# A change to a kernel

A Trainium2 kernel in Tile for eight cores. Each change is traced through the code before it is run; then its result is given, and at the end why.

## The inputs

From the reference program:

~~~python
kernel_name = 'mk_xattn_seq_d1_seqx_r4_dbc7b7'
~~~

The reference program's inputs, by name, type and shape, before any split over the cores:

~~~text
x: bfloat16 [16, 128, 320]
ctx_2048: bfloat16 [16, 128, 512]
L0_xattn_to_q_w: bfloat16 [320, 320]
L0_xattn_to_k_w: bfloat16 [512, 320]
L0_xattn_to_v_w: bfloat16 [512, 320]
L0_xattn_to_k_object_w: bfloat16 [512, 320]
L0_xattn_to_v_object_w: bfloat16 [512, 320]
L0_xattn_to_k_others_w: bfloat16 [512, 320]
L0_xattn_to_v_others_w: bfloat16 [512, 320]
L0_xattn_to_k_ip_w: bfloat16 [512, 320]
L0_xattn_to_v_ip_w: bfloat16 [512, 320]
L0_xattn_to_out_w: bfloat16 [320, 320]
L0_xattn_to_out_b: bfloat16 [320]
~~~

## The kernel

This version passes the check below.

~~~python
import concourse.bass as bass
from concourse import mybir
from concourse.libnrt import (
    PhysicalAddress,
    get_dma_mask_from_physical,
    logical_to_physical_core_id,
)
BF = mybir.dt.bfloat16
F32 = mybir.dt.float32
I32 = mybir.dt.int32
U32 = mybir.dt.uint32
AF = mybir.ActivationFunctionType
ALU = mybir.AluOpType
AX = mybir.AxisListType
ET = mybir.EngineType
ALL = [list(range(8))]
MESH = ("core_a", "core_b", "hbm")
SAFE = -1.0
LO = [0, 77, 120, 124, 128]
SMALL = ["L0_xattn_to_k_object_w", "L0_xattn_to_k_others_w",
         "L0_xattn_to_v_object_w", "L0_xattn_to_v_others_w"]
def _tiles():
    out = []
    for g in (0, 1):
        out.append([[(j, 2 * g + ii, e, 8 * j + 2 * (2 * g + ii) + e, 4 * j + 2 * ii + e)
                     for j in (0, 1) for e in (0, 1)] for ii in (0, 1)])
    out.append([[(2, 2 + ii, e, 16 + 2 * ii + e, 2 * ii + e) for e in (0, 1)] for ii in (0, 1)])
    return out
TILES = _tiles()
def input_shard_spec():
    spec = {"x": (MESH, None, None)}
    for n in SMALL:
        spec[n] = (None, MESH)
    return spec
def kernel(tc, ins, outs):
    nc = tc.nc
    out = outs[0]
    x, ctx = ins["x"], ins["ctx_2048"]
    W = {k: ins["L0_xattn_" + k] for k in
         ("to_q_w", "to_k_w", "to_v_w", "to_k_ip_w", "to_v_ip_w", "to_out_w", "to_out_b")}
    with tc.manual_schedule(), \
            tc.tile_pool(name="c", bufs=1) as cp, \
            tc.tile_pool(name="z", bufs=1, space=bass.MemoryType.PSUM) as zp:
        T = lambda name, shape, dt=BF: cp.tile([128] + shape, dt, name=name)
        pairs = [zp.tile([128, 2, 512], F32, name="pair%d" % i) for i in range(4)]
        B = [pairs[i // 2][:, i % 2] for i in range(8)]
        def ring(ids):
            turn = [0]
            def take(shape, dt=F32):
                ap = B[ids[turn[0] % len(ids)]]
                turn[0] += 1
                if dt is not F32:
                    ap = ap.bitcast(dt)
                n = 1
                for d in shape:
                    n *= d
                ap = ap[:, 0:n]
                if len(shape) > 1:
                    names = "abc"[:len(shape)]
                    ap = ap.rearrange("p (%s) -> p %s" % (" ".join(names), " ".join(names)),
                                      **dict(zip(names, shape)))
                return ap
            return take
        S, O, M = ring([0, 1, 2, 3]), ring([4, 5]), ring([6, 7])
        ctxs = T("ctxs", [512])
        nc.scalar.dma_start(out=ctxs[:], in_=ctx[:, 77:85, :])
        wsm = T("wsm", [4, 4, 40])
        for m, n in enumerate(SMALL):
            [nc.sync, nc.scalar][m % 2].dma_start(out=wsm[:, m], in_=ins[n].rearrange("(p j) d -> p j d", j=4))
        pid = nc.sync.partition_id()
        ct = T("ct", [2, 512])
        nc.sync.dma_start(out=ct[:], in_=ctx[bass.ds(pid * 2, 2), :, :].rearrange("b t c -> t b c"))
        xs = T("xs", [2, 320])
        nc.scalar.dma_start(out=xs[:], in_=x.rearrange("b t c -> t b c"))
        wq = cp.tile([80, 4, 320], BF, name="wq")
        nc.scalar.dma_start(out=wq[:], in_=W["to_q_w"].rearrange("(p j) d -> p j d", j=4))
        wkt, wki, wvt, wvi = [T(n, [4, 320]) for n in ("to_k_w", "to_k_ip_w", "to_v_w", "to_v_ip_w")]
        def loadw(t, name):
            nc.sync.dma_start(out=t[:], in_=W[name].rearrange("(p j) d -> p j d", j=4))
        loadw(wkt, "to_k_w")
        loadw(wki, "to_k_ip_w")
        warm = T("warm", [1], F32)
        nc.gpsimd.memset(warm[:], 0.0)
        pmf = T("pmf", [128], I32)
        nc.gpsimd.iota(pmf[:], [[-1, 128]], base=0, channel_multiplier=1)
        nc.scalar.activation(warm[:], warm[:], AF.Exp)
        wz = T("wz", [512])
        nc.vector.memset(wz[:].bitcast(U32), 0)
        wps = M([512])
        def spin(n, cols=512):
            for _ in range(n):
                nc.tensor.matmul(wps[:, 0:cols], wz[:, 0:128], wz[:, 0:cols], start=True, stop=True)
        kvs = T("kvs", [2, 2, 320])
        nc.vector.memset(kvs[:].rearrange("p a b c -> p (a b c)").bitcast(U32), 0)
        ident = T("ident", [128])
        nc.vector.tensor_scalar(ident[:], pmf[:], 0, None, op0=ALU.is_equal)
        pidx = pmf[:, 0:1]
        pb = T("pb", [2], I32)
        nc.vector.tensor_scalar(pb[:, 0:1], pidx, 4, None, op0=ALU.bitwise_and)
        nc.vector.tensor_scalar(pb[:, 1:2], pidx, 16, None, op0=ALU.bitwise_and)
        msk = T("msk", [4], F32)
        nc.vector.tensor_scalar(msk[:, 0:1], pb[:, 0:1], 0, None, op0=ALU.is_equal)
        nc.vector.tensor_scalar(msk[:, 1:2], pb[:, 0:1], 4, None, op0=ALU.is_equal)
        nc.vector.tensor_scalar(msk[:, 2:3], pb[:, 1:2], 0, None, op0=ALU.is_equal)
        nc.vector.tensor_scalar(msk[:, 3:4], pb[:, 1:2], 16, None, op0=ALU.is_equal)
        cti = T("cti", [4, 2, 128])
        nc.vector.memset(cti[:].rearrange("p a b c -> p (a b c)").bitcast(U32), 0)
        vb = T("vb", [2, 20, 68])
        nc.vector.memset(vb[:].rearrange("p a b c -> p (a b c)").bitcast(U32), 0)
        vseg = vb[:, :, :, 0:64].rearrange("p b h (s d) -> p b h s d", d=16)
        on = T("on", [2, 3, 4, 128])
        nc.gpsimd.memset(on[:, :, 2, :, 64:128], 0.0)
        ot = T("ot", [2, 3, 128])
        nc.gpsimd.memset(ot[64:128, :, 2], 1.0)
        gat = T("gat", [8, 2, 320])
        ctsT = T("ctsT", [4, 128])
        ctT = T("ctT", [4, 2, 77])
        xt = cp.tile([80, 4, 2, 128], BF, name="xt")
        fidx = T("fidx", [128], I32)
        nc.gpsimd.iota(fidx[:], [[1, 128]], base=0, channel_multiplier=0)
        ones = T("ones", [128])
        nc.gpsimd.memset(ones[:], 1.0)
        si = T("si", [6], I32)
        nc.gpsimd.iota(si[:], [[-4, 6]], base=128, channel_multiplier=1)
        spin(5)
        tp = O([4, 128], BF)
        for j in range(4):
            nc.tensor.transpose(tp[:, j], ctxs[:, j::4], ident[:])
        nc.vector.tensor_copy(ctsT[:], tp[:])
        ge = T("ge", [5], F32)
        for s, lo in enumerate(LO):
            nc.vector.tensor_scalar(ge[:, s:s + 1], pidx, lo, None, op0=ALU.is_ge)
        seg = T("seg", [4], F32)
        nc.vector.tensor_tensor(seg[:], ge[:, 0:4], ge[:, 1:5], op=ALU.subtract)
        nc.vector.tensor_copy(vb[:].rearrange("p b h c -> p (b h) c")[:, :, 64:68],
                              seg[:].unsqueeze(1).broadcast_to([128, 40, 4]))
        hp = T("hp", [129], I32)
        nc.vector.tensor_scalar(hp[:, 0:128], fidx[:], 4, None, op0=ALU.logical_shift_right)
        nc.vector.tensor_scalar(hp[:, 128:129], pidx, 4, None, op0=ALU.logical_shift_right)
        hpf = T("hpf", [1], F32)
        nc.vector.tensor_copy(hpf[:], hp[:, 128:129])
        blk = T("blk", [128])
        nc.vector.tensor_scalar(blk[:], hp[:, 0:128], hpf[:], None, op0=ALU.is_equal)
        spin(2)
        sp = O([4, 40])
        for j in range(4):
            nc.tensor.matmul(sp[:], ctsT[:, j], wsm[:, :, j], start=j == 0, stop=j == 3)
        stmp = T("stmp", [2, 40], F32)
        ssb = T("ssb", [2, 40])
        nc.vector.tensor_scalar(stmp[:], sp[:, 0::2], msk[:, 0:1], None, op0=ALU.mult)
        nc.vector.scalar_tensor_tensor(ssb[:], sp[:, 1::2], msk[:, 1:2], stmp[:],
                                       op0=ALU.mult, op1=ALU.add)
        with tc.collective(replica_groups=ALL, shared_outs=[kvs[:]], sems=1) as cc:
            tot = 0
            for w in (0, 1):
                tot += cc.remote_dma_broadcast_einops(
                    kvs[120:128, w].rearrange("q b (R d) -> q b R d", R=8), ssb[:, w],
                    remote_sem=cc.sems[0], rearrange="R (S b q) d -> S q b R d",
                    sizes={"b": 2, "q": 8})
            cc.wait_inc(cc.sems[0], tot, acquire=[kvs[:]])
        nc.vector.tensor_copy(wvt[:, 0, 0:1], ssb[:, 0, 0:1])
        loadw(wvt, "to_v_w")
        loadw(wvi, "to_v_ip_w")
        wo = T("wo", [3, 320])
        for j in (0, 1):
            nc.sync.dma_start(out=wo[64 * j:64 * j + 64, 0:2],
                              in_=W["to_out_w"][128 * j:128 * j + 128].rearrange("(g r) c -> r g c", g=2))
        nc.sync.dma_start(out=wo[0:64, 2], in_=W["to_out_w"][256:320])
        nc.sync.dma_start(out=wo[64:65, 2], in_=W["to_out_b"][:].unsqueeze(0))
        for b in (0, 1):
            xp = S([4, 128], BF)
            for j in range(4):
                nc.tensor.transpose(xp[0:80, j], xs[:, b, j::4], ident[:])
            nc.scalar.copy(xt[:, :, b], xp[0:80])
        spin(1)
        for b in (0, 1):
            tp = S([4, 128], BF)
            for j in range(4):
                nc.tensor.transpose(tp[:, j], ct[:, b, j::4], ident[:])
            nc.vector.tensor_copy(ctT[:, :, b], tp[:, :, 0:77])
            nc.scalar.copy(cti[:, :, b, 77:120], tp[:, :, 85:128])
        qT = T("qT", [3, 2, 128])
        amax = T("amax", [6], F32)
        kT = T("kT", [3, 2, 128])
        ke = [[T("ke%d%d" % (j, e), [2, 128]) for e in (0, 1)] for j in range(3)]
        for j in range(3):
            lo = min(128 * j, 192)
            qp = [O, O, M][j]([2, 128])
            for c in range(4):
                nc.tensor.matmul(qp[:], wq[:, c, lo:lo + 128], xt[:, c], start=c == 0, stop=c == 3)
            nc.scalar.copy(qT[:, j], qp[:])
            nc.vector.tensor_reduce(amax[:, j:j + 1], qT[:, j], axis=AX.XY, op=ALU.max, apply_absolute_value=True)
        kps = [S([2, 128]) for j in range(3)]
        for w, rhs, lo_, hi_ in ((wkt, ctT[:], 0, 77), (wki, cti[:, :, :, 77:120], 77, 120)):
            for j in range(3):
                lo = min(128 * j, 192)
                for c in range(4):
                    nc.tensor.matmul(kps[j][:, :, lo_:hi_], w[:, c, lo:lo + 128], rhs[:, c],
                                     start=c == 0, stop=c == 3)
        for j in range(3):
            lo = min(128 * j, 192)
            for b in (0, 1):
                nc.tensor.matmul(kps[j][:, b, 120:128], kvs[:, 0, b, lo:lo + 128], ident[:, 120:128],
                                 start=True, stop=True)
            nc.scalar.copy(kT[:, j], kps[j][:])
            if j < 2:
                for e in (0, 1):
                    nc.vector.tensor_scalar(ke[j][e][:], kT[:, j], msk[:, 2 + e:3 + e], None, op0=ALU.mult)
        def vproj(s, b, bank, between=lambda: None):
            m = 77 if s == 0 else 128
            vp = bank[:, 0:320].rearrange("p (a b) -> p a b", a=20)
            for c in range(4):
                nc.tensor.matmul(vp[0:m], [ctT, cti][s][:, c, b, 0:m], [wvt, wvi][s][:, c],
                                 start=c == 0, stop=c == 3)
                between()
            return vseg[0:m, b, :, s], vp[0:m]
        steps = [(b, g) for b in (0, 1) for g in range(3)]
        st = {}
        osb = T("osb", [2, 320])
        def scores(n, pair, shift=None):
            b, g = steps[n]
            st[n] = [pairs[pair][:, ii].rearrange("p (k q) -> p k q", q=128) for ii in (0, 1)]
            for k in range(len(TILES[g][0])):
                for ii in (0, 1):
                    j, i, e, h, slot = TILES[g][ii][k]
                    r = slice(32 * i, 32 * i + 32)
                    nc.tensor.matmul(st[n][ii][:, k], ke[j][e][r, b], qT[r, j, b], start=True, stop=shift is None)
                    if shift is not None:
                        nc.tensor.matmul(st[n][ii][:, k], shift[0][r, 2 * j + e], shift[1][r, b],
                                         start=False, stop=True)
                yield
        pt = [T("pt%d" % n, [2, 4, 128]) for n in range(6)]
        rl = [T("rl%d" % n, [8, 4], F32) for n in range(6)]
        def expo(n):
            m = len(TILES[steps[n][1]][0])
            for ii in (0, 1):
                nc.scalar.activation(pt[n][:, ii, 0:m], st[n][ii][:, 0:m], AF.Exp, scale=0.25)
        om = {}
        def omat(n, pair):
            b, g = steps[n]
            om[n] = pairs[pair][:].rearrange("p a (h c) -> p (a h) c", c=128)
            for ii in (0, 1):
                for k, (j, i, e, h, slot) in enumerate(TILES[g][ii]):
                    nc.tensor.matmul(om[n][:, slot, 0:68], pt[n][:, ii, k], vb[:, b, h], start=True, stop=True)
        def recip(n):
            m = 2 * len(TILES[steps[n][1]][0])
            nc.vector.reciprocal(rl[n][:, 0:m], om[n][:, 0:m, 64:68])
        def norm(n):
            b, g = steps[n]
            m = 2 * len(TILES[g][0])
            nc.vector.tensor_tensor(
                on[:, b, g, :, 0:16 * m].rearrange("p s (h d) -> p h s d", d=16),
                om[n][:, 0:m, 0:64].rearrange("p h (s d) -> p h s d", d=16),
                rl[n][:, 0:m].unsqueeze(3).broadcast_to([128, m, 4, 16]), op=ALU.mult)
        def comb(ns, bank):
            op = bank.rearrange("p (g t) -> p g t", t=128)
            for n in ns:
                b, g = steps[n]
                for s in range(4):
                    nc.tensor.matmul(op[:, g], on[:, b, g, s], ident[:], start=s == 0, stop=s == 3)
            return b, op
        def trans(b_op, gs):
            b, op = b_op
            m = 64 if 2 in gs else 128
            nc.scalar.copy(ot[0:m, b, gs[0]:gs[-1] + 1], op[0:m, gs[0]:gs[-1] + 1])
        fp = {}
        def proj(b, g, pair, evac=(nc.vector.tensor_copy, nc.scalar.copy)):
            if g < 0:
                fp[b] = [pairs[pair][:, c, 0:160] for c in (0, 1)]
            for c in (0, 1):
                cs = slice(160 * c, 160 * c + 160)
                if g < 0:
                    nc.tensor.matmul(fp[b][c], ident[:], xs[:, b, cs], start=True, stop=False)
                    continue
                m = 128 if g < 2 else 65
                nc.tensor.matmul(fp[b][c], ot[0:m, b, g], wo[0:m, g, cs], start=False, stop=g == 2)
                if g == 2:
                    evac[c](osb[:, b, cs], fp[b][c])
        for b in (0, 1):
            for s in (2, 3):
                nc.gpsimd.tensor_scalar(vseg[96:128, b, :, s],
                                        kvs[96:128, 1, b].rearrange("p (h d) -> p h d", d=16),
                                        seg[96:128, s:s + 1], None, op0=ALU.mult)
        def maxima(b):
            negm = T("negm%d" % b, [4, 8, 4])
            nc.vector.memset(negm[:], 0.0)
            for banks in TILES:
                for heads in banks:
                    sq = S([4, 128])
                    for k, (j, i, e, h, slot) in enumerate(heads):
                        r = slice(32 * i, 32 * i + 32)
                        nc.tensor.matmul(sq[:, k], qT[r, j, b], ke[j][e][r, b], start=True, stop=True)
                    n, i, t = len(heads), heads[0][1], 2 * heads[0][0]
                    for s in range(4):
                        nc.vector.tensor_reduce(negm[:, i, t:t + n, s], sq[:, 0:n, LO[s]:LO[s + 1]],
                                                axis=AX.X, op=ALU.max, negate=True)
            tp = M([128], BF)
            nc.tensor.transpose(tp[:], negm[:].rearrange("p i s t -> p (i s t)"), ident[:])
            nc.vector.tensor_copy(negT[:, b], tp[:])
        def run(*gens):
            gens = list(gens)
            while gens:
                gens = [g for g in gens if next(g, run) is not run]
        def exact():
            sm = T("sm", [6], I32)
            nc.vector.tensor_scalar(sm[:], si[:], 31, None, op0=ALU.bitwise_and)
            ind = T("ind", [6, 128])
            for s in range(4):
                nc.vector.tensor_scalar(ind[:, :, LO[s]:LO[s + 1]],
                                        sm[:].unsqueeze(2).broadcast_to([128, 6, LO[s + 1] - LO[s]]),
                                        s, None, op0=ALU.is_equal)
            for b in (0, 1):
                maxima(b)
                for g in range(3):
                    n = 3 * b + g
                    run(scores(n, 1, (ind, negT)))
                    expo(n)
                    omat(n, 2)
                    recip(n)
                    norm(n)
                    trans(comb([n], B[6]), [g])
                for g in range(-1, 3):
                    proj(b, g, 0)
        negT = T("negT", [2, 128])
        def send(cc):
            for arm in tc.SwitchCoreId([ET.Pool], n=128):
                rank = arm.logical % 8
                phys = lambda r: logical_to_physical_core_id(arm.logical - rank + r, arm.node_id_4)
                dst = phys(0)
                pa_ = PhysicalAddress.from_phys(dst, node_id=arm.node_id_4)
                if rank:
                    cc.rebase()
                for b in (0, 1):
                    if rank:
                        cc.remote_dma(gat[:, rank, b], osb[:, b], remote_sem=cc.sems[2 * b + rank // 4],
                                      dma_engine_mask=get_dma_mask_from_physical(phys(rank), dst),
                                      pid=pa_.pnc, routing_id=pa_.rid)
        def receive(cc):
            for arm in tc.SwitchCoreId([ET.Pool], n=128):
                rank = arm.logical % 8
                phys = lambda r: logical_to_physical_core_id(arm.logical - rank + r, arm.node_id_4)
                dst = phys(0)
                if rank == 0:
                    cc.wait_entry_barrier(synchronizes=[gat[:]])
                    for b in (0, 1):
                        for f, ranks in enumerate((range(1, 4), range(4, 8))):
                            n = sum(bin(get_dma_mask_from_physical(phys(r), dst)).count("1") for r in ranks)
                            cc.wait_inc(cc.sems[2 * b + f], n, acquire=[gat[:, ranks[0]:ranks[-1] + 1, b]])
        ok, cnti, aprod = T("ok", [3]), T("cnti", [1], I32), T("aprod", [3])
        def kmax(j):
            nc.vector.tensor_reduce(amax[:, 3 + j:4 + j], kT[:, j], axis=AX.XY, op=ALU.max, apply_absolute_value=True)
        bnd, cnt = B[6][:, 80:83], B[6][:, 84:85]
        def bound():
            nc.tensor.matmul(bnd, blk[:], aprod[:], start=True, stop=True)
        def within():
            nc.vector.tensor_scalar(ok[:], bnd, 4.0 * SAFE, None, op0=ALU.is_le)
        def count():
            for j in range(3):
                nc.tensor.matmul(cnt, ones[:], ok[:, j:j + 1], start=j == 0, stop=j == 2)
        def counted():
            nc.vector.tensor_copy(cnti[:], cnt)
        def main(cc):
            V, A = nc.vector.tensor_copy, nc.scalar.copy
            vt0 = vproj(0, 0, B[4])
            A(*vt0)
            s0 = scores(0, 0)
            vt1 = vproj(0, 1, B[5], lambda: next(s0, 0))
            run(s0)
            expo(0)
            for e in (0, 1):
                nc.vector.tensor_scalar(ke[2][e][:], kT[:, 2], msk[:, 2 + e:3 + e], None, op0=ALU.mult)
            V(*vt1)
            run(scores(1, 1))
            expo(1)
            vi0 = vproj(1, 0, B[6])
            V(*vi0)
            kmax(0)
            kmax(1)
            omat(0, 2)
            recip(0)
            run(scores(2, 0))
            expo(2)
            kmax(2)
            norm(0)
            nc.vector.tensor_tensor(aprod[:], amax[:, 0:3], amax[:, 3:6], op=ALU.mult)
            run(scores(3, 1))
            expo(3)
            omat(1, 3)
            bound()
            recip(1)
            within()
            norm(1)
            run(scores(4, 0))
            vi1 = vproj(1, 1, B[5])
            A(*vi1)
            expo(4)
            omat(2, 2)
            recip(2)
            norm(2)
            run(scores(5, 1))
            omat(3, 3)
            count()
            recip(3)
            counted()
            norm(3)
            c0 = comb([0, 1, 2], B[0])
            trans(c0, [0, 1])
            expo(5)
            trans(c0, [2])
            omat(4, 2)
            recip(4)
            safe = nc.values_load(cnti[0:1, 0:1], engines=(ET.PE, ET.Activation, ET.DVE, ET.Pool),
                                  min_val=0, max_val=384,
                                  skip_runtime_bounds_check_because="only compared with 384")
            omat(5, 3)
            recip(5)
            norm(4)
            for g in range(-1, 3):
                proj(0, g, 1, (A, A))
            with tc.If(safe == 384, preferred_fallthrough_block=True) as cmp:
                norm(5)
                c1 = comb([3, 4], B[0])
                trans(c1, [0, 1])
                proj(1, -1, 2)
                c1 = comb([5], B[1])
                trans(c1, [2])
                proj(1, 0, 2)
                proj(1, 1, 2)
                proj(1, 2, 2)
                send(cc)
            with cmp.Else():
                exact()
                send(cc)
            receive(cc)
        with tc.collective(replica_groups=ALL, shared_outs=[gat[:]], sems=4) as cc:
            main(cc)
        ov = out[:, :, :].rearrange("(r b) t c -> b t r c", b=2)
        with tc.If(pid == 0):
            for lo, hi in ((1, 4), (4, 8)):
                nc.sync.dma_start(out=ov[0][:, lo:hi], in_=gat[:, lo:hi, 0])
            for b in (0, 1):
                nc.sync.dma_start(out=ov[b][:, 0], in_=osb[:, b])
            for lo, hi in ((1, 4), (4, 8)):
                nc.sync.dma_start(out=ov[1][:, lo:hi], in_=gat[:, lo:hi, 1])
~~~

## The check

Each version is built for the chip and then run in the instruction-level simulator with its race detector on. The run must end, and the outputs must be finite and agree with the reference within bounds. A version can fail by a data race, a semaphore race, a deadlock, NaN or inf, wrong values, a read of memory that it has not written, or a refusal by the build. The simulator fills memory that was never written with NaN and refuses most reads of bytes that still belong to an earlier tile. Tile gives a tile its slot at its first write; tiles of one tag take their slots in the order in which the code first writes them, while other ready work may be reordered; a deadlock over slots is found when the kernel is built. The race detector takes semaphore waits and drains, with what follows from them, as order. Queue order serves between TensorE's matmuls and transposes, except in the row-tile case below; on another engine it does not order a compute instruction's write after an earlier compute instruction's read, whatever the distance. It also counts as data races, when nothing orders them, two engines on one PSUM bank and 32-partition quadrant, reads included; two matmuls from different row tiles of one tiling mode into one bank and quadrant; and two Pool instructions in which different Q7 cores both read or both write the same 16 partitions, the cores being counted from each operand's start partition. A wait on an engine's compute instruction covers its earlier compute instructions. Most reads of SBUF or PSUM bytes last written under another tensor's name are refused, padding included.

## Change 1, to the kernel above

~~~diff
--- before.py
+++ after.py
@@ -19,14 +19,13 @@
 LO = [0, 77, 120, 124, 128]
 SMALL = ["L0_xattn_to_k_object_w", "L0_xattn_to_k_others_w",
          "L0_xattn_to_v_object_w", "L0_xattn_to_v_others_w"]
-def _tiles():
-    out = []
-    for g in (0, 1):
-        out.append([[(j, 2 * g + ii, e, 8 * j + 2 * (2 * g + ii) + e, 4 * j + 2 * ii + e)
-                     for j in (0, 1) for e in (0, 1)] for ii in (0, 1)])
-    out.append([[(2, 2 + ii, e, 16 + 2 * ii + e, 2 * ii + e) for e in (0, 1)] for ii in (0, 1)])
-    return out
-TILES = _tiles()
+def _head(h):
+    return min(h // 8, 2), h % 8 // 2 + 2 * (h // 16), h % 2, h
+HEADS = [[[0, 1, 4, 5], [2, 3, 6]], [[8, 9, 12, 13], [10, 11, 7]], [[14, 16, 18], [17, 15, 19]]]
+TILES = [[[_head(h) for h in bank] for bank in tile] for tile in HEADS]
+FIRST, SIZE = [0, 7, 14], [7, 7, 6]
+ROWS = [[_head(h) for h in range(20) if _head(h)[1] == i and _head(h)[0] in js]
+        for i in range(4) for js in ((0, 1), (2,)) if i > 1 or js == (0, 1)]
 def input_shard_spec():
     spec = {"x": (MESH, None, None)}
     for n in SMALL:
@@ -42,8 +41,7 @@
             tc.tile_pool(name="c", bufs=1) as cp, \
             tc.tile_pool(name="z", bufs=1, space=bass.MemoryType.PSUM) as zp:
         T = lambda name, shape, dt=BF: cp.tile([128] + shape, dt, name=name)
-        pairs = [zp.tile([128, 2, 512], F32, name="pair%d" % i) for i in range(4)]
-        B = [pairs[i // 2][:, i % 2] for i in range(8)]
+        B = [zp.tile([128, 512], F32, name="bank%d" % i)[:] for i in range(8)]
         def ring(ids):
             turn = [0]
             def take(shape, dt=F32):
@@ -109,9 +107,8 @@
         nc.vector.memset(vb[:].rearrange("p a b c -> p (a b c)").bitcast(U32), 0)
         vseg = vb[:, :, :, 0:64].rearrange("p b h (s d) -> p b h s d", d=16)
         on = T("on", [2, 3, 4, 128])
-        nc.gpsimd.memset(on[:, :, 2, :, 64:128], 0.0)
         ot = T("ot", [2, 3, 128])
-        nc.gpsimd.memset(ot[64:128, :, 2], 1.0)
+        nc.gpsimd.memset(ot[96:128, :, 2], 1.0)
         gat = T("gat", [8, 2, 320])
         ctsT = T("ctsT", [4, 128])
         ctT = T("ctT", [4, 2, 77])
@@ -162,11 +159,9 @@
         loadw(wvt, "to_v_w")
         loadw(wvi, "to_v_ip_w")
         wo = T("wo", [3, 320])
-        for j in (0, 1):
-            nc.sync.dma_start(out=wo[64 * j:64 * j + 64, 0:2],
-                              in_=W["to_out_w"][128 * j:128 * j + 128].rearrange("(g r) c -> r g c", g=2))
-        nc.sync.dma_start(out=wo[0:64, 2], in_=W["to_out_w"][256:320])
-        nc.sync.dma_start(out=wo[64:65, 2], in_=W["to_out_b"][:].unsqueeze(0))
+        nc.sync.dma_start(out=wo[0:112, 0:2], in_=W["to_out_w"][0:224].rearrange("(g r) c -> r g c", g=2))
+        nc.sync.dma_start(out=wo[0:96, 2], in_=W["to_out_w"][224:320])
+        nc.sync.dma_start(out=wo[96:97, 2], in_=W["to_out_b"][:].unsqueeze(0))
         for b in (0, 1):
             xp = S([4, 128], BF)
             for j in range(4):
@@ -217,12 +212,14 @@
         steps = [(b, g) for b in (0, 1) for g in range(3)]
         st = {}
         osb = T("osb", [2, 320])
-        def scores(n, pair, shift=None):
+        def scores(n, banks, shift=None):
             b, g = steps[n]
-            st[n] = [pairs[pair][:, ii].rearrange("p (k q) -> p k q", q=128) for ii in (0, 1)]
-            for k in range(len(TILES[g][0])):
+            st[n] = [B[i].rearrange("p (k q) -> p k q", q=128) for i in banks]
+            for k in range(4):
                 for ii in (0, 1):
-                    j, i, e, h, slot = TILES[g][ii][k]
+                    if k >= len(TILES[g][ii]):
+                        continue
+                    j, i, e, h = TILES[g][ii][k]
                     r = slice(32 * i, 32 * i + 32)
                     nc.tensor.matmul(st[n][ii][:, k], ke[j][e][r, b], qT[r, j, b], start=True, stop=shift is None)
                     if shift is not None:
@@ -232,47 +229,47 @@
         pt = [T("pt%d" % n, [2, 4, 128]) for n in range(6)]
         rl = [T("rl%d" % n, [8, 4], F32) for n in range(6)]
         def expo(n):
-            m = len(TILES[steps[n][1]][0])
             for ii in (0, 1):
+                m = len(TILES[steps[n][1]][ii])
                 nc.scalar.activation(pt[n][:, ii, 0:m], st[n][ii][:, 0:m], AF.Exp, scale=0.25)
         om = {}
-        def omat(n, pair):
+        def omat(n, bank):
             b, g = steps[n]
-            om[n] = pairs[pair][:].rearrange("p a (h c) -> p (a h) c", c=128)
+            om[n] = B[bank][:, 0:68 * SIZE[g]].rearrange("p (h c) -> p h c", c=68)
             for ii in (0, 1):
-                for k, (j, i, e, h, slot) in enumerate(TILES[g][ii]):
-                    nc.tensor.matmul(om[n][:, slot, 0:68], pt[n][:, ii, k], vb[:, b, h], start=True, stop=True)
+                for k, (j, i, e, h) in enumerate(TILES[g][ii]):
+                    nc.tensor.matmul(om[n][:, h - FIRST[g]], pt[n][:, ii, k], vb[:, b, h], start=True, stop=True)
         def recip(n):
-            m = 2 * len(TILES[steps[n][1]][0])
-            nc.vector.reciprocal(rl[n][:, 0:m], om[n][:, 0:m, 64:68])
+            nc.vector.reciprocal(rl[n][:, 0:SIZE[steps[n][1]]], om[n][:, :, 64:68])
         def norm(n):
             b, g = steps[n]
-            m = 2 * len(TILES[g][0])
+            m = SIZE[g]
             nc.vector.tensor_tensor(
                 on[:, b, g, :, 0:16 * m].rearrange("p s (h d) -> p h s d", d=16),
-                om[n][:, 0:m, 0:64].rearrange("p h (s d) -> p h s d", d=16),
+                om[n][:, :, 0:64].rearrange("p h (s d) -> p h s d", d=16),
                 rl[n][:, 0:m].unsqueeze(3).broadcast_to([128, m, 4, 16]), op=ALU.mult)
         def comb(ns, bank):
-            op = bank.rearrange("p (g t) -> p g t", t=128)
+            op = B[bank].rearrange("p (g t) -> p g t", t=128)
             for n in ns:
                 b, g = steps[n]
+                m = 16 * SIZE[g]
                 for s in range(4):
-                    nc.tensor.matmul(op[:, g], on[:, b, g, s], ident[:], start=s == 0, stop=s == 3)
+                    nc.tensor.matmul(op[0:m, g], on[:, b, g, s, 0:m], ident[:], start=s == 0, stop=s == 3)
             return b, op
         def trans(b_op, gs):
             b, op = b_op
-            m = 64 if 2 in gs else 128
+            m = 16 * SIZE[gs[-1]]
             nc.scalar.copy(ot[0:m, b, gs[0]:gs[-1] + 1], op[0:m, gs[0]:gs[-1] + 1])
         fp = {}
-        def proj(b, g, pair, evac=(nc.vector.tensor_copy, nc.scalar.copy)):
+        def proj(b, g, banks, evac=(nc.vector.tensor_copy, nc.scalar.copy)):
             if g < 0:
-                fp[b] = [pairs[pair][:, c, 0:160] for c in (0, 1)]
+                fp[b] = [B[i][:, 0:160] for i in banks]
             for c in (0, 1):
                 cs = slice(160 * c, 160 * c + 160)
                 if g < 0:
                     nc.tensor.matmul(fp[b][c], ident[:], xs[:, b, cs], start=True, stop=False)
                     continue
-                m = 128 if g < 2 else 65
+                m = 16 * SIZE[g] + g // 2
                 nc.tensor.matmul(fp[b][c], ot[0:m, b, g], wo[0:m, g, cs], start=False, stop=g == 2)
                 if g == 2:
                     evac[c](osb[:, b, cs], fp[b][c])
@@ -284,16 +281,15 @@
         def maxima(b):
             negm = T("negm%d" % b, [4, 8, 4])
             nc.vector.memset(negm[:], 0.0)
-            for banks in TILES:
-                for heads in banks:
-                    sq = S([4, 128])
-                    for k, (j, i, e, h, slot) in enumerate(heads):
-                        r = slice(32 * i, 32 * i + 32)
-                        nc.tensor.matmul(sq[:, k], qT[r, j, b], ke[j][e][r, b], start=True, stop=True)
-                    n, i, t = len(heads), heads[0][1], 2 * heads[0][0]
-                    for s in range(4):
-                        nc.vector.tensor_reduce(negm[:, i, t:t + n, s], sq[:, 0:n, LO[s]:LO[s + 1]],
-                                                axis=AX.X, op=ALU.max, negate=True)
+            for row in ROWS:
+                sq = S([4, 128])
+                for k, (j, i, e, h) in enumerate(row):
+                    r = slice(32 * i, 32 * i + 32)
+                    nc.tensor.matmul(sq[:, k], qT[r, j, b], ke[j][e][r, b], start=True, stop=True)
+                n, i, t = len(row), row[0][1], 2 * row[0][0]
+                for s in range(4):
+                    nc.vector.tensor_reduce(negm[:, i, t:t + n, s], sq[:, 0:n, LO[s]:LO[s + 1]],
+                                            axis=AX.X, op=ALU.max, negate=True)
             tp = M([128], BF)
             nc.tensor.transpose(tp[:], negm[:].rearrange("p i s t -> p (i s t)"), ident[:])
             nc.vector.tensor_copy(negT[:, b], tp[:])
@@ -313,14 +309,14 @@
                 maxima(b)
                 for g in range(3):
                     n = 3 * b + g
-                    run(scores(n, 1, (ind, negT)))
+                    run(scores(n, (2, 3), (ind, negT)))
                     expo(n)
-                    omat(n, 2)
+                    omat(n, 4)
                     recip(n)
                     norm(n)
-                    trans(comb([n], B[6]), [g])
+                    trans(comb([n], 6), [g])
                 for g in range(-1, 3):
-                    proj(b, g, 0)
+                    proj(b, g, (0, 1))
         negT = T("negT", [2, 128])
         def send(cc):
             for arm in tc.SwitchCoreId([ET.Pool], n=128):
@@ -349,7 +345,7 @@
         ok, cnti, aprod = T("ok", [3]), T("cnti", [1], I32), T("aprod", [3])
         def kmax(j):
             nc.vector.tensor_reduce(amax[:, 3 + j:4 + j], kT[:, j], axis=AX.XY, op=ALU.max, apply_absolute_value=True)
-        bnd, cnt = B[6][:, 80:83], B[6][:, 84:85]
+        bnd, cnt = B[5][:, 480:483], B[5][:, 484:485]
         def bound():
             nc.tensor.matmul(bnd, blk[:], aprod[:], start=True, stop=True)
         def within():
@@ -362,71 +358,70 @@
         def main(cc):
             V, A = nc.vector.tensor_copy, nc.scalar.copy
             vt0 = vproj(0, 0, B[4])
-            A(*vt0)
-            s0 = scores(0, 0)
-            vt1 = vproj(0, 1, B[5], lambda: next(s0, 0))
-            run(s0)
+            V(*vt0)
+            run(scores(0, (0, 1)))
             expo(0)
             for e in (0, 1):
                 nc.vector.tensor_scalar(ke[2][e][:], kT[:, 2], msk[:, 2 + e:3 + e], None, op0=ALU.mult)
-            V(*vt1)
-            run(scores(1, 1))
-            expo(1)
+            run(scores(1, (2, 3)))
             vi0 = vproj(1, 0, B[6])
             V(*vi0)
             kmax(0)
+            vt1 = vproj(0, 1, B[7])
+            A(*vt1)
+            expo(1)
+            omat(0, 4)
+            recip(0)
+            run(scores(2, (0, 1)))
+            expo(2)
             kmax(1)
-            omat(0, 2)
-            recip(0)
-            run(scores(2, 0))
-            expo(2)
+            norm(0)
             kmax(2)
-            norm(0)
             nc.vector.tensor_tensor(aprod[:], amax[:, 0:3], amax[:, 3:6], op=ALU.mult)
-            run(scores(3, 1))
+            run(scores(3, (2, 3)))
             expo(3)
-            omat(1, 3)
+            omat(1, 5)
             bound()
             recip(1)
             within()
             norm(1)
-            run(scores(4, 0))
-            vi1 = vproj(1, 1, B[5])
+            run(scores(4, (0, 1)))
+            vi1 = vproj(1, 1, B[7])
             A(*vi1)
             expo(4)
-            omat(2, 2)
+            omat(2, 4)
             recip(2)
             norm(2)
-            run(scores(5, 1))
-            omat(3, 3)
+            run(scores(5, (2, 3)))
+            omat(3, 5)
             count()
             recip(3)
             counted()
             norm(3)
-            c0 = comb([0, 1, 2], B[0])
+            c0 = comb([0, 1, 2], 6)
             trans(c0, [0, 1])
             expo(5)
             trans(c0, [2])
-            omat(4, 2)
+            omat(4, 4)
             recip(4)
             safe = nc.values_load(cnti[0:1, 0:1], engines=(ET.PE, ET.Activation, ET.DVE, ET.Pool),
                                   min_val=0, max_val=384,
                                   skip_runtime_bounds_check_because="only compared with 384")
-            omat(5, 3)
+            omat(5, 5)
             recip(5)
             norm(4)
             for g in range(-1, 3):
-                proj(0, g, 1, (A, A))
+                proj(0, g, (0, 1), (A, A))
             with tc.If(safe == 384, preferred_fallthrough_block=True) as cmp:
                 norm(5)
-                c1 = comb([3, 4], B[0])
+                c1 = comb([3, 4], 7)
                 trans(c1, [0, 1])
-                proj(1, -1, 2)
-                c1 = comb([5], B[1])
+                proj(1, -1, (2, 3))
+                c1 = comb([5], 6)
                 trans(c1, [2])
-                proj(1, 0, 2)
-                proj(1, 1, 2)
-                proj(1, 2, 2)
+                proj(1, 0, (2, 3))
+                proj(1, 1, (2, 3))
+                proj(1, 2, (2, 3))
                 send(cc)
             with cmp.Else():
                 exact()
~~~

### Trace

1. The hunks in order.
 - `_head`, `HEADS`, `TILES`, `FIRST`, `SIZE`, `ROWS`: head-to-bank grouping; tiles hold 7, 7 and 6 heads.
 - `pairs` becomes eight one-bank PSUM tiles `B`.
 - `on` loses a memset; the memset of ones on `ot` moves to partitions 96:128.
 - `wo` loads: 112, 112 and 96 rows, with the bias at row 96.
 - `scores`, `expo`: two banks given by index, uneven lengths.
 - `omat`, `recip`, `norm`: one bank, pitch 68.
 - `comb`, `trans`, `proj`: 112- or 96-row groups.
 - `maxima`: loops over `ROWS`.
 - `exact`, `bnd`/`cnt`, `main`: new bank numbers and a new order.

2. Head map. `_head(h)` gives j = min(h//8, 2), i = h%8//2 + 2*(h//16), e = h%2.
 - Heads 0..7 have i = 0,0,1,1,2,2,3,3 with j = 0. Heads 8..15 repeat that with j = 1. Heads 16..19 have i = 2,2,3,3 with j = 2.
 - This agrees with the old formula: the old head 8j+2i+e, and 16+2ii+e with i = 2+ii.
 - `HEADS` covers 0..6, 7..13 and 14..19 once each, so `h - FIRST[g]` runs 0..6, 0..6 and 0..5. The indices close.

3. `omat`: `B[bank][:, 0:68 * SIZE[g]]` is 476 columns for 7 heads and 408 for 6, both within 512. Every product is 68 columns with start and stop set, so no partial sum is open when a later start clears bits in that bank. `recip` reads `[:, :, 64:68]` into `rl[:, 0:7]`, shapes 7x4 on both sides. Closed.

4. `bnd` is columns 480:483 and `cnt` 484:485 of bank 5, beyond 476. `bound()` follows `omat(1, 5)`; TensorE then writes a bank that VectorE reads in `recip(1)`. Both use the tile `bank5`, and Tile serializes pairs of different engines on one bank of one tensor. The three matmuls of `count()` run without another start between them. Closed.

5. Uninitialised bytes: is `on` read where the removed memset used to write? `norm` writes `0:16 * m`, that is 112 or 96 columns, and `comb` reads `on[:, b, g, s, 0:m]` with the same m. The output is `op[0:m, g]`, and `trans` copies m rows: `gs = [0, 1]` gives 112, `[2]` gives 96. `proj` takes m = 16*7 + 0 = 112 for g = 0 and 1, and 96 + 1 = 97 for g = 2. Row 96 of `ot` is 1.0 from the memset and row 96 of `wo` is the bias. Input rows 0..111, 112..223 and 224..319 match 16 columns a head. Closed by `nc.gpsimd.memset(ot[96:128, :, 2], 1.0)` and the `wo[96:97, 2]` load.

6. `maxima`: does each `sq` bank hold a single row tile? `ROWS` selects by `_head(h)[1] == i`: i = 0 gives 0,1,8,9; i = 2 gives 4,5,12,13 and then 16,17. Each list has one i, with t = 0 or 4. Columns `2*j+e` match `shift[0][r, 2 * j + e]`. Closed.

7. `scores`: does each score bank hold a single row tile? The operands are `ke[j][e][r, b]` and `qT[r, j, b]` with `r = slice(32 * i, 32 * i + 32)`, so K = 32 and the row tile is i. The output is `st[n][ii][:, k]`: 128 partitions, all four quadrants, and 128 columns of one bank. First trip, `scores(0, (0, 1))`, lists [0,1,4,5] and [2,3,6]:
 - k=0: head 0, i=0, bank 0; head 2, i=1, bank 1.
 - k=1: head 1, i=0, bank 0; head 3, i=1, bank 1.
 - k=2: head 4, i=2, bank 0; head 6, i=3, bank 1.
 - k=3: head 5, i=2, bank 0.

 Bank 0 therefore takes writes from row tile 0 and row tile 2. Bank 1 takes them from tiles 1 and 3.

8. The old lists, for comparison: tile g, bank ii held (j, 2g+ii, e) for j and e in 0,1, so heads 0,1,8,9 with i = 0 throughout. The old third tile had i = 2 alone in one bank and i = 3 alone in the other. One row tile per bank held in every step; the new grouping drops that.

9. Does anything order head 1 before head 4? Between them on TensorE stands only head 3, a matmul of row tile 1 into bank 1. No other engine's instruction touches bank 0 between them, since `expo(0)` comes after the whole `run(scores(0, (0, 1)))`, so no semaphore wait falls there. Columns 128:256 and 256:384 differ, but the Trainium skill's page "PSUM — Partial Sum Buffer" says different row tiles may not access one PSUM bank at the same time, that software must keep them apart, and that two such writes into one bank and quadrant raise the collision. Tile gives two TensorE instructions queue order only, which does not suffice across row tiles. The Trainium skill's page "TensorE: Matmul & The Clock Gate" shows matmuls of different row groups starting about 4 ns apart, so the overlap is real.

10. Middle and last trips. `scores(1, (2, 3))`: bank 2 takes 8,9 (i=0) then 12,13 (i=2); bank 3 takes 10,11 (i=1) then 7 (i=3). `scores(2, (0, 1))`: lists [14,16,18] and [17,15,19] give i = 3,2,3 in bank 0 and 2,3,3 in bank 1. All six steps mix, as do those in `exact`.

11. Remaining bank uses in `main`. Bank 7 takes vt1, evacuated by `A(*vt1)`, then vi1, then `comb([3, 4], 7)`; bank 6 takes vi0, later c0 and then `comb([5], 6)`. These are full-height contractions, and each evacuation by another engine is tracked. Closed.

12. Weighing. Shapes, indices, values and initialised bytes hold. The one fault is step 7's mixture of row tiles in one score bank. It lies on the unconditional path from the first `scores` on, and the check counts that pair of matmuls as a data race. The forecast is a race report between TensorE writes in bank 0.

Verdict before the run: it fails with a data race (chance of passing: 4 in 100).

### Result

The version failed with a data race.

~~~text
concourse.bass_interp.WorkerRaceCondition: Worker process crashed during simulation: 1 (exit code 1), 2 (exit code 1), 3 (exit code 1), 4 (exit code 1), 5 (exit code 1), 6 (exit code 1), 7 (exit code 1), 8 (exit code 1)
Worker 1 raised bass_rust.PsumBankConflict: PSUM bank conflict (core 0): PE WRITE(bank0_102) and the earlier PE WRITE(bank0_102) both use PSUM bank 0, partitions 0-31, and nothing orders them: the earlier instruction is PE instruction #162 and engine PE is only synchronized with PE instructions through #144. PSUM collision: two Tensor Engine matmuls from different row tiles (stationary operands at SBUF partitions 0 and 64, tiling mode 32x128) write the same PSUM bank quadrant (partitions 0-127 and 0-127) without ordering. The PE array runs different row tiles of one tiling mode concurrently; o [cut]
Prior Instruction I-333 :  PE Matmult out=[dt.float32@bank0_102_set+128:[[512, 128], [1, 128]]] in=[dt.bfloat16@qT_239_set:[[768, 32], [1, 128]], dt.bfloat16@ke01_243_set:[[256, 32], [1, 128]]] start_tensor_calc=True stop_tensor_calc=True tile_size=(32, 128) tile_position=(0, 0) ldweights=False  layer=timed_kernel
Current Instruction I-335 :  PE Matmult out=[dt.float32@bank0_102_set+256:[[512, 128], [1, 128]]] in=[dt.bfloat16@qT_239_set+49152:[[768, 32], [1, 128]], dt.bfloat16@ke00_242_set+16384:[[256, 32], [1, 128]]] start_tensor_calc=True stop_tensor_calc=True tile_size=(32, 128) tile_position=(64, 0) ldweights=False  layer=timed_kernel
Prior Instruction Traceback:
File "kernel.py", line 431, in kernel
main(cc)
File "kernel.py", line 362, in main
run(scores(0, (0, 1)))
File "kernel.py", line 299, in run
gens = [g for g in gens if next(g, run) is not run]
File "kernel.py", line 224
~~~

## Trying a fix

Step 7 found it: `I-333` is head 1, row tile 0 (`tile_position=(0, 0)`), at `bank0_102` column 128; `I-335` is head 4, row tile 2 (`(64, 0)`), at column 256. `HEADS` must give each score bank one row tile; its order fixes the slots, so the `wo` rows must follow.

~~~diff
--- before.py
+++ after.py
@@ -22,7 +22,7 @@
 def _head(h):
     return min(h // 8, 2), h % 8 // 2 + 2 * (h // 16), h % 2, h
-HEADS = [[[0, 1, 4, 5], [2, 3, 6]], [[8, 9, 12, 13], [10, 11, 7]], [[14, 16, 18], [17, 15, 19]]]
+HEADS = [[[0, 1, 8, 9], [4, 5, 12]], [[2, 3, 10, 11], [6, 7, 14]], [[13, 16, 17], [15, 18, 19]]]
 TILES = [[[_head(h) for h in bank] for bank in tile] for tile in HEADS]
-FIRST, SIZE = [0, 7, 14], [7, 7, 6]
+ORDER, SIZE = [sorted(sum(t, [])) for t in HEADS], [7, 7, 6]
 ROWS = [[_head(h) for h in range(20) if _head(h)[1] == i and _head(h)[0] in js]
         for i in range(4) for js in ((0, 1), (2,)) if i > 1 or js == (0, 1)]
@@ -160,6 +160,10 @@
         loadw(wvi, "to_v_ip_w")
         wo = T("wo", [3, 320])
-        nc.sync.dma_start(out=wo[0:112, 0:2], in_=W["to_out_w"][0:224].rearrange("(g r) c -> r g c", g=2))
-        nc.sync.dma_start(out=wo[0:96, 2], in_=W["to_out_w"][224:320])
+        for k in range(4):
+            n = min(32, 112 - 32 * k)
+            nc.sync.dma_start(out=wo[32 * k:32 * k + n, 0:2],
+                              in_=W["to_out_w"][64 * k:64 * k + 64].rearrange("(g r) c -> r g c", g=2)[0:n])
+        nc.sync.dma_start(out=wo[0:16, 2], in_=W["to_out_w"][208:224])
+        nc.sync.dma_start(out=wo[16:96, 2], in_=W["to_out_w"][240:320])
         nc.sync.dma_start(out=wo[96:97, 2], in_=W["to_out_b"][:].unsqueeze(0))
         for b in (0, 1):
@@ -239,5 +243,5 @@
             for ii in (0, 1):
                 for k, (j, i, e, h) in enumerate(TILES[g][ii]):
-                    nc.tensor.matmul(om[n][:, h - FIRST[g]], pt[n][:, ii, k], vb[:, b, h], start=True, stop=True)
+                    nc.tensor.matmul(om[n][:, ORDER[g].index(h)], pt[n][:, ii, k], vb[:, b, h], start=True, stop=True)
         def recip(n):
             nc.vector.reciprocal(rl[n][:, 0:SIZE[steps[n][1]]], om[n][:, :, 64:68])
~~~

The six lists now have i = 0, 2, 1, 3, 2, 3, one row tile each, and `expo` stands between two uses of a bank. The sizes stay 7, 7, 6. Sorted slots are 0,1,4,5,8,9,12, then 2,3,6,7,10,11,14, then 13,15..19, which the new `wo` loads follow in 16-row pieces. The main risk is a wrong row, giving wrong values, or a fault in the new bank order that the race hid; both seem small. Chance of passing: 86 in 100.

The patched version passed the check.

The pass confirms that the mixed row tiles were the reported fault and that the new `wo` rows and slots fit together; `SAFE = -1.0` makes the threshold in `within` -4.0, and `bnd`, a sum of products of absolute maxima, is never negative, so the run took the `exact` arm and did not execute the other one. The patched version was not run on a chip. The patch cures the fault and keeps the 7, 7, 6 grouping. It gives up contiguous heads per group: six `wo` weight loads replace two. "16-row pieces" is inexact: the loads fill 32, 16 or 80 partitions of `wo`.

## Why change 1 failed

TensorE's queue order does not serve across row tiles of one tiling mode that write one bank and quadrant; a semaphore wait or an explicit drain between them, or one row tile per bank and quadrant, is needed. Before the change the lists kept one i per bank, and `expo` stood between two uses of a bank. A chip would be harmed: the Trainium skill's page "PSUM — Partial Sum Buffer" reports error 1004 measured for such writes at 4 or more fp32 columns per matmul, and these write 128.

The trace in hindsight. The forecast was right. Step 7 decided it, with step 9 giving the missing order, and step 8 is borne out by the code. Step 10 also holds: recounted, the first tile has i = 0,0,2,2 and 1,1,3, the second the same, and the third 3,2,3 and 2,3,3; steps 3 to 5 of `steps` repeat these lists.

The failing run stopped in `scores(0, (0, 1))`, so it did not test the doubts closed in trace steps 3 to 6 and 11. The patched version passed with the pitch of 68, the `bnd` and `cnt` columns, the ones at row 96 and the bank order in `main` unchanged, which supports steps 3, 4 and 5 there, and step 11 except for `comb([3, 4], 7)` and `comb([5], 6)`, which stand in the arm that was not taken. In step 5 the input rows and in step 3 the slots now follow another head order, and step 6 concerns `maxima`, which is reached through `exact`, the arm that was taken, so the pass supports it too.

To carry over. When a change regroups small-K matmuls over PSUM banks, list for every bank and 32-partition quadrant the start partition of each matmul's operands, and check that it gets a single row tile unless a semaphore wait or a drain orders the writes.
